# A change to a kernel

A Trainium2 kernel in raw Bass. Each change is traced through the code before it is run; then its result is given, and at the end why.

## The inputs

From the reference program:

~~~python
kernel_name = 'mk_xattn_ffn_d2_seqx_r8_4615c4'
~~~

The reference program's inputs, by name, type and shape:

~~~text
x: float32 [64, 128, 128]
ctx_768: float32 [64, 77, 96]
mask_BxS2_bf1: bool [64, 77]
L0_xattn_Wq: float32 [128, 128]
L0_xattn_Wk: float32 [96, 128]
L0_xattn_Wv: float32 [96, 128]
L0_xattn_Wo: float32 [128, 128]
L0_ffn_wf: float32 [128, 128]
L0_ffn_uf: float32 [128, 128]
L0_ffn_bf: float32 [128]
L0_ffn_wi: float32 [128, 128]
L0_ffn_ui: float32 [128, 128]
L0_ffn_bi: float32 [128]
L0_ffn_wc: float32 [128, 128]
L0_ffn_uc: float32 [128, 128]
L0_ffn_bc: float32 [128]
L0_ffn_wo: float32 [128, 128]
L0_ffn_uo: float32 [128, 128]
L0_ffn_bo: float32 [128]
L0_ffn_in_c: float32 [128]
L1_xattn_W_d2v: float32 [128, 96]
L1_xattn_b_d2v: float32 [128]
L1_xattn_W_img: float32 [128, 128]
L1_xattn_b_img: float32 [128]
L1_xattn_W_txt: float32 [128, 128]
L1_xattn_b_txt: float32 [128]
L1_xattn_W_att0: float32 [64, 128]
L1_xattn_b_att0: float32 [64]
L1_xattn_W_att1: float32 [64, 128]
L1_xattn_b_att1: float32 [64]
L1_xattn_W_f1: float32 [512, 256]
L1_xattn_b_f1: float32 [512]
L1_xattn_W_f2: float32 [128, 512]
L1_xattn_b_f2: float32 [128]
L1_ffn_rms_w: float32 [128]
L1_ffn_gate_w: float32 [8, 128]
L1_ffn_W1: float32 [8, 128, 512]
L1_ffn_b1: float32 [8, 512]
L1_ffn_W2: float32 [8, 512, 128]
L1_ffn_b2: float32 [8, 128]
~~~

## The kernel

This version passes the check below. Parts that the changes do not touch are left out, as marked.

~~~python
from contextlib import ExitStack
import numpy as np
import concourse.bass as bass
from concourse import mybir
P = 128
B, S, D = 64, 128, 128
M, CD = 77, 96
H, HD = 16, 8
Q = 4
F = 512
E = 8
NT = B * S
NC = B * M
# ... lines 14 to 16 left out
G4 = 4
NG = B // G4
# ... lines 19 to 21 left out
RW = D + 4
MEAN, SCORE, TOKEN, RSTD = range(4)
MAGIC = 12582912.0
# ... lines 25 to 31 left out
AX = mybir.AxisListType
# ... lines 33 to 35 left out
def batches(eng, depth, body, count=B, unroll=2):
    lo = -(-depth // unroll) * unroll
    turns = (count - lo) // unroll
    for i in range(lo):
        body(i, i % unroll, lambda n, i=i: 0 <= i - n < count)
    with eng.Fori(0, turns) as turn:
        for u in range(unroll):
            body(turn * unroll + (lo + u), u, lambda n: True)
    for i in range(lo + turns * unroll, count + depth - 1):
        body(i, i % unroll, lambda n, i=i: 0 <= i - n < count)
def wait(eng, sem, value):
    if isinstance(value, int) and value <= 0:
        return
    eng.wait_ge(sem, value)
C_ID, C_KM, C_VM, C_TRI, C_IOTA, C_INV, C_T = 0, 128, 144, 656, 784, 792, 800
# ... lines 51 to 74 left out
def xattn_ffn_kernel(nc, a, out):
    with ExitStack() as ctx:
# ... lines 77 to 80 left out
        psum = ctx.enter_context(nc.psum_tensor("psum", [P, 8, 512], F32))
        ps = [psum[:, n, :] for n in range(8)]
        X = sb("X", [P, B, RW])
# ... lines 84 to 86 left out
        ident = cst[:, C_ID:C_ID + P]
        kT = sb("kT", [P, NC])
        qimg = sb("qimg", [P, NC], BF16)
# ... lines 90 to 99 left out
        bcol = sb("bcol", [P, 16])
# ... lines 101 to 105 left out
        identb = sb("identb", [P, P], BF16)
# ... lines 107 to 112 left out
        ternd = {"d2v": tern[0:CD, 0:128], "img": tern[:, 128:256], "txt": tern[:, 256:384],
# ... lines 114 to 118 left out
        AMAX, AALL, IS, INV, K_TMP, EPS5, EPS6, NHALF, K_TXT, K_A0, K_A1, S_IMG, K_F1, K_H, K_F2 = \
# ... lines 120 to 122 left out
        def col(n, rows=P):
            return sc[0:rows, n:n + 1]
# ... lines 125 to 146 left out
        with nc.Block() as block:
            @block.sync
            def _(sp):
# ... lines 150 to 152 left out
                for b in range(0, B, 16):
                    sp.dma_start(X[:, b:b + 16, 0:D], a["x"][b * S:(b + 16) * S, :]
                                 .rearrange("(b s) d -> s b d", s=S)).then_inc(s_x, 16)
# ... lines 156 to 165 left out
            def _(act):
# ... lines 167 to 170 left out
                act.dma_start(bcol[:], a["bcol"]).then_inc(s_load, 16)
# ... lines 172 to 174 left out
                act.activation(warm[:], bcol[:, 0:1], ACT.Exp).then_inc(s_act, 1)
                for n, name in enumerate(STREAMS):
# ... lines 177 to 179 left out
                    with act.Fori(0, NCH // 2) as turn:
                        for u in range(2):
                            act.wait_ge(s_prod, turn * 2 + (n * NCH + u + 1))
                            act.activation(
                                dst[:, bass.ds((turn * 2 + u) * CH, CH)], ps[u][:, 0:CH],
                                ACT.Identity, bias=bcol[:, n - 1:n] if n else 0.0,
                                scale=col(K_TMP) if n else 1.0).then_inc(s_bank, 1)
# ... lines 187 to 202 left out
            def _(pe):
# ... lines 204 to 206 left out
                for n, (name, w) in enumerate((("kT", WK[0:CD]), ("vis", ternd["d2v"]),
# ... lines 208 to 211 left out
                    with pe.Fori(0, NCH // 2) as turn:
                        for u in range(2):
                            pe.wait_ge(s_bank, turn * 2 + (n * NCH + u + 1))
                            pe.matmul(ps[u][:, 0:CH], w, src[:, bass.ds((turn * 2 + u) * CH, CH)],
                                      start=True, stop=True).then_inc(s_prod, 1)
                    if n == 0:
                        for b in range(B):
# ... lines 219 to 221 left out
                            mm = pe.matmul(ps[2 + g % 2][0:M, j * D:(j + 1) * D],
                                           ctxT[:, b * M:(b + 1) * M], WV[0:CD], start=True, stop=True)
                            if j == G4 - 1:
                                mm.then_inc(s_vprod, 1)
            @block.vector
            def _(dve):
# ... lines 228 to 234 left out
                dve.tensor_reduce(col(AMAX, CD), ctxT, AX.X, ALU.max,
                                  apply_absolute_value=True).then_inc(s_allin, 1)
# ... lines 237 to 251 left out
                dve.tensor_copy(identb[:], ident).then_inc(s_wred, 1)
# ... lines 253 to 284 left out
                for n in (1, 2):
                    dve.wait_ge(s_bank, 2 + (n + 1) * NCH)
                    dve.tensor_reduce(col(AMAX), work[:, 0:NC], AX.X, ALU.max,
                                      apply_absolute_value=True).then_inc(s_allin, 1)
# ... lines 289 to 305 left out
        qT = [sb(f"qT{n}", [P, S]) for n in range(2)]
# ... lines 307 to 319 left out
        QW = Q * M
# ... lines 321 to 333 left out
        with nc.Block() as block:
            @block.vector
            def _(dve):
# ... lines 337 to 345 left out
                def body(i, par, live):
                    b0, b1, b2, b3, b4, b5, b6 = (i - n for n in range(7))
                    odd = 1 - par
                    def peaks(q):
                        dve.wait_ge(e["score"], b2 * 4 + (q + 1))
                        wait(dve, e["sub"], b2 * 4 + (q - 3))
                        s4 = bank_s[q % 2][:, 0:QW].rearrange("p (g m) -> p g m", g=Q)
                        dve.tensor_reduce(peak[:, q, :], s4, AX.X, ALU.max).then_inc(e["peak"], 1)
                    def less(q):
                        dve.wait_ge(e["peak"], b2 * 4 + (q + 1))
                        if q == 0:
                            wait(dve, e["pt"], b2 * 4 - 4)
                        s4 = bank_s[q % 2][:, 0:QW].rearrange("p (g m) -> p g m", g=Q)
                        dve.tensor_tensor(
                            prob[par][:, q * QW:(q + 1) * QW].rearrange("p (g m) -> p g m", g=Q),
                            s4, peak[:, q, :, None].to_broadcast([P, Q, M]), ALU.subtract
                            ).then_inc(e["sub"], 1)
                    if live(2):
                        peaks(0)
                    if live(1):
                        dve.wait_ge(e["rs1"], b1 + 1)
                        wait(dve, e["xnp"], b1 - 1)
                        dve.tensor_scalar(xn[odd][:], row(b1), mom1[odd][:, 0:1], rs1[odd][:],
                                          ALU.subtract, ALU.mult).then_inc(e["xn"], 1)
# ... lines 370 to 372 left out
                    if live(5):
                        dve.wait_ge(e["rs2"], b5 + 1)
                        wait(dve, e["x1p"], b5)
                        dve.tensor_scalar(x1n[:], row(b5), mom2[odd][:, 0:1], rs2[odd][:],
                                          ALU.subtract, ALU.mult).then_inc(e["x1n"], 1)
                    if live(2):
                        less(1)
                    if live(4):
# ... lines 381 to 383 left out
                        dve.tensor_tensor(attT[:], bank_o[:, 0:S], rrep[:], ALU.mult
                                          ).then_inc(e["att"], 1)
                    if live(3):
                        dve.wait_ge(e["exp"], b3 * 2 + 2)
                        wait(dve, e["rtot"], b3)
                        dve.tensor_reduce(
                            total[:].rearrange("p (g q) -> p q g", q=Q),
                            prob[odd][:, 0:H * M].rearrange("p (q g m) -> p q g m", q=Q, g=Q),
                            AX.X, ALU.add).then_inc(e["total"], 1)
# ... lines 393 to 409 left out
                    if live(6):
                        dve.wait_ge(e["mix"], b6 * 2 + (2 + MIX0))
                        dve.scalar_tensor_tensor(out=state[:], in0=keep[:], scalar=0.5,
                                                 in1=fresh[:], op0=ALU.mult, op1=ALU.add
                                                 ).then_inc(e["state"], 1)
                    if live(2):
                        peaks(2)
# ... lines 417 to 421 left out
                    if live(2):
                        less(2)
                        peaks(3)
# ... lines 425 to 429 left out
                    if live(2):
                        less(3)
# ... lines 432 to 440 left out
                batches(dve, 7, body)
            @block.scalar
            def _(act):
                act.activation(warm[:], bcol[:, 0:1], ACT.Exp).then_inc(s_act, 1)
                def body(i, par, live):
                    b1, b2, b3, b4, b5, b6 = (i - n for n in range(1, 7))
                    odd = 1 - par
                    def turned(q):
                        act.wait_ge(e["pt"], b3 * 4 + (q + 1))
                        wait(act, e["pv"], b3 * 4 + (q - 1))
                        act.copy(pts[q % 2][:], bank_t[q % 2][:]).then_inc(e["pte"], 1)
                    def exponentials(half):
                        act.wait_ge(e["sub"], b2 * 4 + (2 * half + 2))
                        part = prob[par][:, 2 * half * QW:(2 * half + 2) * QW]
                        act.activation(part, part, ACT.Exp).then_inc(e["exp"], 1)
                    if live(4):
                        act.wait_ge(e["rp"], b4 + 1)
                        wait(act, e["att"], b4)
                        act.copy(rrep[:], bank_w[:, 0:128]).then_inc(e["rrep"], 1)
                    if live(3):
                        turned(0)
                        turned(1)
                    if live(6):
                        act.wait_ge(e["gates"], b6 + 1)
                        wait(act, e["mix"], b6 * 2 + 3)
                        act.activation(gate[:], bank_g[:, 0:384].rearrange("p (g s) -> p g s", g=3),
                                       ACT.Tanh).then_inc(e["tanh"], 1)
                        act.copy(HX[:, cols(b6)], bank_g[:, 384:512]).then_inc(e["hx"], 1)
                    if live(1):
                        act.wait_ge(e["xnp"], b1 + 1)
                        wait(act, e["qp"], b1)
                        act.copy(xnT[:], bank_x[:, 0:128]).then_inc(e["xnT"], 1)
                    if live(2):
                        exponentials(0)
                    if live(3):
                        turned(2)
                    if live(5):
# ... lines 478 to 490 stand in the diff
                        act.wait_ge(e["rtot"], b3 + 1)
                        wait(act, e["rp"], b3)
                        act.copy(rwide[:], rtot[:, :, None].to_broadcast([P, H, HD])
                                 ).then_inc(e["rwide"], 1)
                batches(act, 7, body)
            @block.gpsimd
            def _(pool):
                def body(i, par, live):
                    b0, b1, b2, b3, b4 = (i - n for n in range(5))
                    odd = 1 - par
                    if live(1):
                        wait(pool, e["score"], b1 * 4 - 4)
                        pool.tensor_tensor(
                            kblk[odd].rearrange("p (h m) -> p h m", m=M),
                            kT[:, None, bass.ds(b1 * M, M)].to_broadcast([P, H, M]),
                            cst[:, C_KM:C_KM + H, None].to_broadcast([P, H, M]), ALU.mult
                            ).then_inc(e["kb"], 1)
                    if live(2):
                        wait(pool, e["pv"], b2 * 4 - 4)
                        pool.tensor_tensor(
                            vm[par][0:M], V[:, None, cols(b2)].to_broadcast([M, Q, D]),
                            cst[0:M, C_VM:C_VM + Q * D].rearrange("p (q d) -> p q d", q=Q), ALU.mult
                            ).then_inc(e["vm"], 1)
                    if live(4):
                        pool.wait_ge(e["mom2"], b4 + 1)
                        wait(pool, e["rs2"], b4)
                        pool.tensor_tensor(ve2[:], mom2[par][:, 1:2], col(EPS5), ALU.add
# ... lines 518 to 522 left out
                    if live(0):
                        pool.wait_ge(e["mom1"], b0 + 1)
                        wait(pool, e["rs1"], b0)
                        pool.tensor_tensor(ve1[:], mom1[par][:, 1:2], col(EPS5), ALU.add
# ... lines 527 to 531 left out
                batches(pool, 7, body)
            @block.tensor
            def _(pe):
                def body(i, par, live):
                    b1, b2, b3, b4, b5, b6 = (i - n for n in range(1, 7))
                    odd = 1 - par
                    def scores(q):
                        bank = bank_s[q % 2][:, 0:QW]
                        wait(pe, e["sub"], b2 * 4 + (q - 1))
                        pe.matmul(bank.rearrange("p (g m) -> p g m", g=Q), onesb[:],
                                  maskneg[:, None, bass.ds(b2 * M, M)].to_broadcast([P, Q, M]),
                                  start=True, stop=False)
                        pe.matmul(bank, qT[par][:], kblk[par][:, q * QW:(q + 1) * QW],
                                  start=False, stop=True).then_inc(e["score"], 1)
                    def turn(q):
                        wait(pe, e["pte"], b3 * 4 + (q - 1))
                        for g in range(Q):
                            at = (Q * q + g) * M
                            mm = pe.transpose(bank_t[q % 2][:, g * S:(g + 1) * S],
                                              prob[odd][:, at:at + P], ident)
                        mm.then_inc(e["pt"], 1)
                    def values(q):
                        pe.wait_ge(e["pte"], b3 * 4 + (q + 1))
                        for g in range(Q):
                            mm = pe.matmul(bank_o[32 * g:32 * g + 32, 0:S],
                                           vm[odd][:, q, 32 * g:32 * g + 32],
                                           pts[q % 2][:, g * S:(g + 1) * S],
                                           start=(q == 0), stop=(q == Q - 1))
                        mm.then_inc(e["pv"], 1)
# ... lines 561 to 570 left out
                    if live(6):
# ... lines 572 to 583 left out
                        for n, w in enumerate((UF, UI, UC)):
                            mm = pe.matmul(bank_g[:, n * S:(n + 1) * S], w, state[:], start=False,
                                           stop=(n == 2), skip_group_check=True)
                        mm.then_inc(e["gates"], 1)
# ... lines 588 to 591 left out
                    if live(4):
                        pe.wait_ge(e["att"], b4 + 1)
                        pe.matmul(bank_w[:, 128:256], attT[:], WO, start=True, stop=True
                                  ).then_inc(e["wo"], 1)
                    if live(1):
# ... lines 597 to 599 left out
                        pe.transpose(bank_x[:, 0:128], xn[odd][:], ident).then_inc(e["xnp"], 1)
                    if live(3):
                        wait(pe, e["att"], b3)
# ... lines 603 to 609 left out
                    if live(5):
# ... lines 611 to 616 left out
                        pe.transpose(bank_x[:, 256:384], x1n[:], ident).then_inc(e["x1p"], 1)
# ... lines 618 to 621 left out
                    if live(1):
# ... lines 623 to 625 left out
                        pe.matmul(bank_x[:, 128:256], WQ, xnT[:], start=True, stop=True
                                  ).then_inc(e["qp"], 1)
# ... lines 628 to 631 left out
        GW = G4 * D
# ... lines 633 to 637 left out
        mags = sb("mags", [P, NG])
        f = {n: sem("f_" + n) for n in "cf cfin pre tanh x2 stat mom ve rs shift ln mag".split()}
        def group(t, g):
            return t[:, bass.ds(g * GW, GW)]
        def four(ap):
            return ap.rearrange("p (j d) -> p j d", j=G4)
        with nc.Block() as block:
# ... lines 645 to 648 left out
            def _(dve):
# ... lines 650 to 653 left out
                def body(i, par, live):
                    odd = 1 - par
# ... lines 656 to 659 left out
                    if live(1):
# ... lines 661 to 669 left out
                        for j in range(G4):
                            dve.sem_inc(s_tick, 1)
                            dve.bn_aggr(mom3[odd][:, j, :], stat3[:, j, :]).then_inc(f["mom"], 1)
# ... lines 673 to 679 left out
                    if live(4):
                        g = i - 4
                        dve.wait_ge(f["ln"], g + 1)
                        dve.tensor_reduce(mags[:, bass.ds(g, 1)], group(R3, g), AX.X, ALU.max,
                                          apply_absolute_value=True).then_inc(f["mag"], 1)
                batches(dve, 5, body, NG)
                dve.wait_ge(f["mag"], NG)
                dve.tensor_reduce(col(AMAX), mags[:], AX.X, ALU.max).then_inc(s_allin, 1)
                quantum(dve, 4)
                dlink(dve, dve.tensor_tensor(col(K_TXT), col(IS), col(WS + 2), ALU.mult))
            @block.scalar
            def _(act):
                act.activation(warm[:], bcol[:, 0:1], ACT.Exp).then_inc(s_act, 1)
                def body(i, par, live):
                    if live(0):
                        act.wait_ge(f["pre"], i + 1)
                        act.activation(group(HX, i), group(HX, i), ACT.Tanh).then_inc(f["tanh"], 1)
                    if live(3):
                        g = i - 3
                        act.wait_ge(f["shift"], g + 1)
                        for j in range(G4):
                            ins = act.activation(
                                R3[:, bass.ds((g * G4 + j) * D, D)], row(g * G4 + j),
                                ACT.Identity, bias=shift3[1 - par][:, j:j + 1],
                                scale=rs3[1 - par][:, j:j + 1])
                        ins.then_inc(f["ln"], 1)
                batches(act, 5, body, NG)
            @block.gpsimd
            def _(pool):
                def body(i, par, live):
                    if live(0):
                        pool.wait_ge(f["tanh"], i + 1)
                        pool.tensor_tensor(rows4(i), rows4(i), four(group(HX, i)), ALU.add
                                           ).then_inc(f["x2"], 1)
                    if live(2):
# ... lines 715 to 717 left out
                        pool.tensor_tensor(ve3[:], mom3[par][:, :, 1], col(EPS5).to_broadcast([P, G4]),
                                           ALU.add).then_inc(f["ve"], 1)
# ... lines 720 to 723 left out
                batches(pool, 5, body, NG)
                pool.wait_ge(s_allin, 4)
                pool.partition_all_reduce(col(AALL), col(AMAX), P, RMAX).then_inc(s_allout, 1)
        FT = R2
        MW = G4 * M
        EW = MW + (P - M) + 1
        ISE = float(D) ** -0.5
        used = {"work": 0, "kT": 0, "maskneg": 0}
        room = {"work": work[:], "kT": kT[:], "maskneg": maskneg[:].bitcast(F32)}
        def lend(width, dt=F32):
            words = -(-width * 2 // 4) if dt == BF16 else width
            for name, tile in room.items():
                at = used[name]
                if at + words <= tile.shape[1]:
                    used[name] += words
                    t = tile[:, at:at + words]
                    return t.bitcast(dt)[:, 0:width] if dt != F32 else t
            raise AssertionError("no room")
        tq = lend(GW)
        qx = [lend(GW, BF16) for n in range(2)]
        qxT = lend(GW, BF16)
        fus = [[lend(GW) for n in range(4)], [vm[n][:].rearrange("p q d -> p (q d)") for n in range(2)]
               + [pts[n][:] for n in range(2)]]
        kx = [lend(MW) for n in range(2)]
        kp = [lend(2 * GW).rearrange("p (t c) -> p t c", t=2) for n in range(2)]
        p3 = [[lend(EW) for t in range(2)] for n in range(2)]
        p3T = [lend(GW) for n in range(2)]
        mx = [sb(f"mx{n}", [P, G4]) for n in range(2)]
# ... lines 752 to 757 stand in the diff
            for l in LAY:
                h[n + l] = sem("h_" + n + l)
        with nc.Block() as block:
            @block.vector
            def _(dve):
                for n in range(2):
                    dlink(dve, dve.memset(kp[n], 0.0))
                    for t in range(2):
# ... lines 766 to 783 stand in the diff
                    dve.wait_ge(h["sum" + L], g + 1)
                    wait(dve, h["norm" + L], g)
                    dve.reciprocal(rc[l][:], sm[l][:]).then_inc(h["rec" + L], 1)
                    dve.wait_ge(h["rec" + L], g + 1)
                    dve.scalar_tensor_tensor(
# ... lines 789 to 955 stand in the diff
        qavg = lend(B, BF16)
        tq = [lend(GW) for n in range(2)]
        hpk = lend(NG * 4)
        hm = lend(4)
        f1w = ternd["f1"].rearrange("p (k n) -> p k n", k=2)
        f2w = ternd["f2"].rearrange("p (k n) -> p k n", k=4)
        m = {n: sem("m_" + n) for n in "qavg tq qf f1 peak b2 blank fill".split()}
        blank = sb("blank", [P, RW])
        sorted_rows = nc.dram_tensor("sorted_rows", (SORTED, RW), F32, kind="Internal").ap()
        def hidden(pe, bank, g, c):
            pe.matmul(bank, f1w[:, 0, c * P:(c + 1) * P], group(qf, g), start=True, stop=False)
            return pe.matmul(four(bank), f1w[:, 1, c * P:(c + 1) * P],
                             qavg[:, bass.ds(g * G4, G4), None].to_broadcast([P, G4, S]),
                             start=False, stop=True)
        with nc.Block() as block:
            @block.sync
            def _(sp):
                sp.wait_ge(m["blank"], 2)
                sp.dma_start(sorted_rows.rearrange("(p k) w -> p k w", p=P),
                             blank[:, None, :].to_broadcast([P, SORTED // P, RW])
                             ).then_inc(m["fill"], 16)
                sp.wait_ge(m["fill"], 16)
            @block.vector
            def _(dve):
                dlink(dve, dve.tensor_reduce(hm[:, 0:1], mags[:], AX.X, ALU.max))
                dlink(dve, dve.tensor_reduce(hm[:, 1:2], avgT[:], AX.X, ALU.max,
                                             apply_absolute_value=True))
# ... lines 983 to 985 left out
                dlink(dve, dve.tensor_scalar(avgT[:], avgT[:], col(INV), MAGIC, ALU.mult, ALU.add))
                dve.tensor_scalar(qavg, avgT[:], MAGIC, None, ALU.subtract).then_inc(m["qavg"], 1)
                def body(i, par, live):
                    if live(0):
                        dve.wait_ge(m["tq"], i + 1)
                        dve.tensor_scalar(group(qf, i), tq[par], MAGIC, None, ALU.subtract
                                          ).then_inc(m["qf"], 1)
                    if live(1):
                        g = i - 1
                        dve.wait_ge(m["f1"], g + 1)
                        dve.tensor_reduce(hpk[:, bass.ds(g * 4, 4)],
                                          psum[:, 4 * (1 - par):4 * (1 - par) + 4, :], AX.X, ALU.max
                                          ).then_inc(m["peak"], 1)
                batches(dve, 2, body, NG)
                dve.wait_ge(m["peak"], NG)
                dlink(dve, dve.tensor_reduce(hm, hpk.rearrange("p (g c) -> p c g", c=4), AX.X, ALU.max))
                dlink(dve, dve.scalar_tensor_tensor(out=hm, in0=hm, scalar=col(K_F1),
                                                    in1=bcol[:, 5:9], op0=ALU.mult, op1=ALU.add))
                dlink(dve, dve.tensor_reduce(hm[:, 0:1], hm, AX.X, ALU.max))
# ... lines 1005 to 1008 left out
                dlink(dve, dve.tensor_scalar(sc[:, B_F1:B_F1 + 4], bcol[:, 5:9], col(INV), None,
                                             ALU.mult))
            @block.scalar
            def _(act):
                act.wait_ge(m["qavg"], 1)
                def body(i, par, live):
                    if live(0):
                        wait(act, m["qf"], i - 1)
                        act.activation(tq[par], group(FT, i), ACT.Copy, bias=MAGIC, scale=col(INV)
                                       ).then_inc(m["tq"], 1)
                batches(act, 2, body, NG)
            @block.gpsimd
            def _(pool):
                pool.wait_ge(s_allin, 5)
                pool.partition_all_reduce(col(AALL), col(AMAX), P, RMAX).then_inc(s_allout, 1)
                with pool.Fori(0, NG) as g:
                    pool.tensor_tensor(rows4(g), rows4(g), brep[:, 1:2, :].to_broadcast([P, G4, D]),
                                       ALU.add).then_inc(m["b2"], 1)
# ... lines 1027 to 1034 left out
            def _(pe):
                pe.wait_ge(m["qavg"], 1)
                def body(i, par, live):
                    if live(1):
# ... lines 1039 to 1041 left out
                        for c in range(4):
                            mm = hidden(pe, ps[4 * (1 - par) + c], g, c)
                        mm.then_inc(m["f1"], 1)
# ... lines 1045 to 1066 left out
        with nc.Block() as block:
# ... lines 1068 to 1076 left out
            def _(dve):
                dve.wait_ge(x["gw"], 16)
                dve.tensor_scalar(gw[:], gw[:], bcol[:, 10:11], None, ALU.mult).then_inc(x["gw"], 1)
                def body(i, par, live):
                    g1, g2, g3, g4 = (i - n for n in range(1, 5))
                    if live(3):
                        dve.wait_ge(x["rs"], g3 + 1)
                        dve.wait_ge(x["mean"], g3 + 1)
                        wait(dve, x["xp"], g3)
                        for j in range(G4):
                            dve.tensor_scalar(xs[:, j * D:(j + 1) * D], row(g3 * G4 + j),
                                              extra(MEAN, g3)[:, j:j + 1], extra(RSTD, g3)[:, j:j + 1],
                                              ALU.subtract, ALU.mult).then_inc(x["xs"], 1)
                    if live(1):
                        dve.wait_ge(x["f2"], g1 + 1)
# ... lines 1092 to 1094 left out
                    if live(2):
                        dve.wait_ge(x["x3"], g2 + 1)
                        wait(dve, x["mom"], g2 * G4)
                        for j in range(G4):
                            dve.sem_inc(s_tick, 1)
                            dve.bn_stats(stat4[:, j, :], row(g2 * G4 + j)).then_inc(x["stat"], 1)
                        dve.wait_ge(x["stat"], g2 * G4 + G4)
                        wait(dve, x["ms"], g2)
                        wait(dve, x["mean"], g2)
# ... lines 1104 to 1106 left out
                        dve.wait_ge(x["mom"], g2 * G4 + G4)
                        wait(dve, x["rs"], g2)
                        dve.tensor_scalar(ms2[:], mom4[:, :, 1], 1.0 + 1e-6, 1e-11, ALU.mult, ALU.add
                                          ).then_inc(x["ms"], 1)
                        dve.tensor_copy(extra(MEAN, g2), mom4[:, :, 0]).then_inc(x["mean"], 1)
                    if live(0):
                        wait(dve, x["f2"], i - 1)
                        for c in range(4):
                            dve.wait_ge(x["relu"], i * 4 + (c + 1))
                            dve.tensor_scalar(qh[par][:, c, :], relu[c], MAGIC, MAGIC, ALU.add,
                                              ALU.subtract).then_inc(x["qh"], 1)
                    if live(4):
                        dve.wait_ge(x["gate"], g4 + 1)
# ... lines 1120 to 1124 left out
            def _(act):
                def body(i, par, live):
                    g3 = i - 3
                    if live(0):
                        for c in range(4):
                            act.wait_ge(x["f1"], i * 4 + (c + 1))
                            wait(act, x["qh"], i * 4 + (c - 3))
                            act.activation(relu[c], ps[c], ACT.Relu, scale=col(K_H),
                                           bias=col(B_F1 + c)).then_inc(x["relu"], 1)
                    if live(3):
                        act.wait_ge(x["xp"], g3 + 1)
                        wait(act, x["gate"], g3)
                        act.copy(xsT, ps[5]).then_inc(x["xsT"], 1)
                batches(act, 5, body, NG)
            @block.gpsimd
            def _(pool):
                def body(i, par, live):
                    g2 = i - 2
                    if live(2):
                        pool.wait_ge(x["ms"], g2 + 1)
# ... lines 1145 to 1148 left out
            def _(pe):
                pe.wait_ge(x["gw"], 17)
                def body(i, par, live):
                    g1, g3 = i - 1, i - 3
# ... lines 1153 to 1156 left out
                    if live(3):
                        pe.wait_ge(x["xs"], g3 * G4 + G4)
                        wait(pe, x["xsT"], g3)
                        for j in range(G4):
                            mm = pe.transpose(ps[5][:, j * S:(j + 1) * S], xs[:, j * D:(j + 1) * D],
                                              ident)
                        mm.then_inc(x["xp"], 1)
                    if live(1):
                        pe.wait_ge(x["qh"], g1 * 4 + 4)
                        wait(pe, x["x3"], g1)
                        for j in range(G4):
                            for c in range(4):
                                mm = pe.matmul(ps[4][:, j * D:(j + 1) * D],
                                               qh[1 - par][:, c, j * S:(j + 1) * S], f2w[:, c, :],
                                               start=(c == 0), stop=(c == 3))
                        mm.then_inc(x["f2"], 1)
                    if live(3):
                        pe.wait_ge(x["xsT"], g3 + 1)
                        wait(pe, x["logit"], g3)
                        for j in range(G4):
                            mm = pe.matmul(ps[6][:, j * E:(j + 1) * E], xsT[:, j * S:(j + 1) * S],
                                           gw[:], start=True, stop=True)
                        mm.then_inc(x["gate"], 1)
# ... lines 1180 to 1184 left out
        pe_, choice, count, thr, before = (lend(EB) for n in range(5))
# ... lines 1186 to 1201 left out
        o = {n: sem("o_" + n) for n in "bias parts rows sub exp oh count pos sorted".split()}
        with nc.Block() as block:
            @block.sync
            def _(sp):
                sp.dma_start(be[:, 0:F], a["b1"]).then_inc(o["bias"], 16)
                sp.dma_start(be[:, F:F + D], a["b2"]).then_inc(o["bias"], 16)
# ... lines 1208 to 1214 left out
            def _(dve):
                wide = lambda t: t[:, None, :].to_broadcast([P, E, B])
                dlink(dve, dve.tensor_reduce(best, logit[:].rearrange("p e b -> p b e"), AX.X, ALU.max))
                dve.tensor_tensor(logit[:], logit[:], wide(best), ALU.subtract).then_inc(o["sub"], 1)
# ... lines 1219 to 1269 left out
                dve.wait_ge(o["bias"], 32)
# ... lines 1271 to 1278 left out
            def _(act):
                act.activation(warm[:], bcol[:, 0:1], ACT.Exp).then_inc(s_act, 1)
                act.wait_ge(o["sub"], 1)
# ... lines 1282 to 1288 left out
            def _(pool):
                pool.wait_ge(o["pos"], 1)
                for b in range(B):
                    pool.indirect_dma_start(sorted_rows[:], bass.IndirectOffsetOnAxis(
                        posi[:, b:b + 1], 0), X[:, b, :], None).then_inc(o["sorted"], 16)
# ... lines 1294 to 1307 left out
        def pairs(i, ph, n=0):
# ... lines 1309 to 1311 left out
        with nc.Block() as block:
# ... lines 1313 to 1324 left out
            def _(dve):
                def body(i, ph, live):
                    g4, g5, odd = i - 4, i - 5, (ph + 1) % 2
                    if live(4):
                        dve.wait_ge(e["tanh"], g4 + 1)
                        wait(dve, e["w2"], g4 - 1)
# ... lines 1331 to 1333 left out
                    if live(5):
                        r = srow[(ph + 3) % SLOTS]
                        dve.wait_ge(e["w2"], g5 + 1)
                        wait(dve, e["put%d" % odd], pairs(g5 - 4, odd))
# ... lines 1338 to 1350 left out
            def _(act):
                act.activation(warm[:], bcol[:, 0:1], ACT.Tanh).then_inc(s_act, 1)
                def body(i, ph, live):
                    g1, g2, g4, odd = i - 1, i - 2, i - 4, (ph + 1) % 2
# ... lines 1355 to 1369 left out
            def _(pe):
                def body(i, ph, live):
                    g1, g2, g3, g5, odd = i - 1, i - 2, i - 3, i - 5, (ph + 1) % 2
                    if live(5):
# ... lines 1374 to 1378 left out
                        for c in range(4):
                            mm = pe.matmul(y, hT6[odd][:, c * P:(c + 1) * P],
# ... lines 1381 to 1391 left out
                    if live(3):
                        pe.wait_ge(e["u"], g3 + 1)
                        wait(pe, e["h"], g3 - 1)
                        for c in range(4):
                            mm = pe.transpose(ps[2 + odd][:, c * P:(c + 1) * P],
# ... lines 1397 to 1404 left out
            def _(pool):
                def body(i, ph, live):
                    if live(5):
                        g5, odd = i - 5, (ph + 1) % 2
# ... lines 1409 to 1459 left out
~~~

## The check

Each version is built for the chip and then run in the instruction-level simulator with its race detector on. The run must end, and the outputs must be finite and agree with the reference within bounds. A version can fail by a data race, a semaphore race, a deadlock, NaN or inf, wrong values, a read of memory that it has not written, or a refusal by the build. The simulator fills memory that was never written with NaN and refuses most reads of bytes that still belong to an earlier tile.

## Change 1, to the kernel above

~~~diff
--- before.py
+++ after.py
@@ -478,13 +478,13 @@
                         act.wait_ge(e["x1p"], b5 + 1)
                         wait(act, e["gates"], b5)
                         act.copy(x1nT[:], bank_x[:, 256:384]).then_inc(e["x1nT"], 1)
+                    if live(3):
+                        turned(3)
                     if live(1):
                         act.wait_ge(e["qp"], b1 + 1)
                         wait(act, e["score"], b1 * 4 - 4)
                         act.activation(qT[odd][:], bank_x[:, 128:256], ACT.Copy, scale=QSCALE
                                        ).then_inc(e["q"], 1)
-                    if live(3):
-                        turned(3)
                     if live(2):
                         exponentials(1)
                     if live(3):
@@ -752,6 +752,8 @@
         sm = [sb(f"sm{n}", [P, G4]) for n in range(2)]
         rc = [sb(f"rc{n}", [P, G4]) for n in range(2)]
         b01 = sb("b01", [P, 2])
+        scored = ps[3][:, 0:MW], ps[7][:, 0:MW]
+        valued = ps[6], ps[1]
         LAY = ("a", "b")
         h = {n: sem("h_" + n) for n in "tq qx qp qT fp fused done mag".split()}
         for n in "kp_ kx kv_ kv score peak sub exp sum rec norm pt pte out add".split():
@@ -766,18 +768,20 @@
                         dlink(dve, dve.memset(p3[n][t][:, MW:EW], 0.0))
                 dlink(dve, dve.tensor_scalar(b01[:], bcol[:, 3:5], 0.1, None, ALU.mult))
                 dve.memset(sm[0][:], 0.0).then_inc(h["done"], 1)
-                def softmax(l, g, ph):
-                    L, p = LAY[l], p3[l][ph % 2][:, 0:MW].rearrange("p (j m) -> p j m", m=M)
-                    s4 = ps[3][:, 0:MW].rearrange("p (j m) -> p j m", m=M)
+                def peaks(l, g):
+                    L, s4 = LAY[l], scored[l].rearrange("p (j m) -> p j m", m=M)
                     dve.wait_ge(h["score" + L], g + 1)
                     wait(dve, h["sub" + L], g)
                     dve.tensor_reduce(mx[l][:], s4, AX.X, ALU.max).then_inc(h["peak" + L], 1)
+                def less(l, g, par):
+                    L, s4 = LAY[l], scored[l].rearrange("p (j m) -> p j m", m=M)
+                    p = p3[l][par][:, 0:MW].rearrange("p (j m) -> p j m", m=M)
                     dve.wait_ge(h["peak" + L], g + 1)
                     wait(dve, h["pt" + L], g - 1)
                     dve.tensor_tensor(p, s4, mx[l][:, :, None].to_broadcast([P, G4, M]), ALU.subtract
                                       ).then_inc(h["sub" + L], 1)
-                def normalise(l, g, ph):
-                    L, p = LAY[l], p3[l][ph % 2][:, 0:MW].rearrange("p (j m) -> p j m", m=M)
+                def normalise(l, g, par):
+                    L, p = LAY[l], p3[l][par][:, 0:MW].rearrange("p (j m) -> p j m", m=M)
                     dve.wait_ge(h["exp" + L], g + 1)
                     wait(dve, h["rec" + L], g)
                     dve.tensor_reduce(sm[l][:], p, AX.X, ALU.add).then_inc(h["sum" + L], 1)
@@ -789,167 +793,180 @@
                         out=p, in0=p, scalar=0.1, in1=rc[l][:, :, None].to_broadcast([P, G4, M]),
                         op0=ALU.mult, op1=ALU.mult).then_inc(h["norm" + L], 1)
                 def body(i, ph, live):
-                    g0, g1, g2, g3, g4, g5 = (i - n for n in range(6))
+                    g0, g2, g4, g5, g7 = (i - n for n in (0, 2, 4, 5, 7))
+                    par, odd = ph % 2, (ph + 1) % 2
+                    if live(4):
+                        dve.wait_ge(h["outa"], g4 + 1)
+                        wait(dve, h["addb"], g4 - 3)
+                        dve.scalar_tensor_tensor(out=fus[1][ph], in0=valued[0], scalar=b01[:, 0:1],
+                                                 in1=fus[0][ph], op0=ALU.add, op1=ALU.add
+                                                 ).then_inc(h["adda"], 1)
+                    if live(2):
+                        peaks(0, g2)
+                    if live(5):
+                        peaks(1, g5)
+                    if live(2):
+                        less(0, g2, par)
+                    if live(5):
+                        less(1, g5, odd)
+                    if live(7):
+                        dve.wait_ge(h["outb"], g7 + 1)
+                        dve.scalar_tensor_tensor(out=group(FT, g7), in0=valued[1],
+                                                 scalar=b01[:, 1:2], in1=fus[1][(ph + 1) % 4],
+                                                 op0=ALU.add, op1=ALU.add).then_inc(h["addb"], 1)
                     if live(0):
                         dve.wait_ge(h["tq"], g0 + 1)
                         wait(dve, h["qp"], g0 - 1)
-                        dve.tensor_scalar(qx[ph % 2], tq, MAGIC, None, ALU.subtract
-                                          ).then_inc(h["qx"], 1)
-                    if live(2):
-                        softmax(0, g2, ph)
-                    if live(4):
-                        softmax(1, g4, ph)
-                    if live(3):
-                        dve.wait_ge(h["outa"], g3 + 1)
-                        wait(dve, h["adda"], g3 - 3)
-                        wait(dve, h["addb"], g3 - 3)
-                        dve.scalar_tensor_tensor(out=fus[1][(ph + 1) % 4], in0=ps[6][:],
-                                                 scalar=b01[:, 0:1], in1=fus[0][(ph + 1) % 4],
-                                                 op0=ALU.add, op1=ALU.add).then_inc(h["adda"], 1)
+                        dve.tensor_scalar(qx[par], tq, MAGIC, None, ALU.subtract).then_inc(h["qx"], 1)
+                    if live(2):
+                        normalise(0, g2, par)
+                    if live(7):
+                        dve.wait_ge(h["addb"], g7 + 1)
+                        dve.tensor_reduce(mags[:, bass.ds(g7, 1)], group(FT, g7), AX.X, ALU.max,
+                                          apply_absolute_value=True).then_inc(h["mag"], 1)
                     if live(5):
-                        dve.wait_ge(h["outb"], g5 + 1)
-                        dve.scalar_tensor_tensor(out=group(FT, g5), in0=ps[6][:],
-                                                 scalar=b01[:, 1:2], in1=fus[1][(ph + 3) % 4],
-                                                 op0=ALU.add, op1=ALU.add).then_inc(h["addb"], 1)
-                    if live(2):
-                        normalise(0, g2, ph)
-                    if live(4):
-                        normalise(1, g4, ph)
-                    if live(5):
-                        dve.wait_ge(h["addb"], g5 + 1)
-                        dve.tensor_reduce(mags[:, bass.ds(g5, 1)], group(FT, g5), AX.X, ALU.max,
-                                          apply_absolute_value=True).then_inc(h["mag"], 1)
-                batches(dve, 6, body, NG, 4)
+                        normalise(1, g5, odd)
+                batches(dve, 8, body, NG, 4)
             @block.scalar
             def _(act):
                 act.activation(warm[:], bcol[:, 0:1], ACT.Exp).then_inc(s_act, 1)
                 act.wait_ge(h["done"], 1)
-                def keys(l, g, ph):
+                def keys(l, g):
                     L = LAY[l]
                     act.wait_ge(h["kp_" + L], g + 1)
                     wait(act, h["score" + L], g)
                     act.activation(kx[l], ps[2][:, 0:MW], ACT.Identity,
                                    bias=bcol[:, 3 + l:4 + l], scale=col(K_A[l])
                                    ).then_inc(h["kx" + L], 1)
+                def weighed(l, g, par):
+                    L = LAY[l]
                     act.wait_ge(h["kv_" + L], g + 1)
                     wait(act, h["out" + L], g - 1)
-                    act.activation(kp[l][0:M, ph % 2, :], ps[4][0:M, :], ACT.Copy,
+                    act.activation(kp[l][0:M, par, :], ps[4][0:M, :], ACT.Copy,
                                    scale=col(K_A[l], M)).then_inc(h["kv" + L], 1)
-                def exponential(l, g, ph):
-                    L, p = LAY[l], p3[l][ph % 2][:, 0:MW]
+                def exponential(l, g, par):
+                    L, p = LAY[l], p3[l][par][:, 0:MW]
                     act.wait_ge(h["sub" + L], g + 1)
                     act.activation(p, p, ACT.Exp, scale=ISE).then_inc(h["exp" + L], 1)
-                def turned(l, g, ph):
+                def turned(l, g):
                     L = LAY[l]
                     act.wait_ge(h["pt" + L], g + 1)
                     wait(act, h["out" + L], g)
                     act.copy(p3T[l], ps[5][:]).then_inc(h["pte" + L], 1)
                 def body(i, ph, live):
-                    g0, g1, g2, g3, g4, g5 = (i - n for n in range(6))
-                    if live(1):
-                        act.wait_ge(h["qp"], g1 + 1)
-                        wait(act, h["fp"], g1)
-                        act.copy(qxT, ps[0][:].bitcast(BF16)[:, 0:GW]).then_inc(h["qT"], 1)
-                        act.wait_ge(h["fp"], g1 + 1)
-                        wait(act, h["adda"], g1 - 3)
-                        act.activation(fus[0][(ph + 3) % 4], ps[1][:], ACT.Identity,
-                                       bias=bcol[:, 2:3], scale=col(K_TXT)).then_inc(h["fused"], 1)
+                    g0, g1, g2, g3, g4, g5, g6 = (i - n for n in range(7))
+                    par, odd = ph % 2, (ph + 1) % 2
                     if live(0):
                         wait(act, h["qx"], g0)
                         act.activation(tq, group(R3, g0), ACT.Copy, bias=MAGIC, scale=col(INV)
                                        ).then_inc(h["tq"], 1)
-                    if live(2):
-                        keys(0, g2, ph)
-                    if live(3):
-                        turned(0, g3, ph)
+                    if live(3):
+                        turned(0, g3)
+                    if live(1):
+                        act.wait_ge(h["qp"], g1 + 1)
+                        wait(act, h["fp"], g1)
+                        act.copy(qxT, ps[0][:].bitcast(BF16)[:, 0:GW]).then_inc(h["qT"], 1)
+                        keys(0, g1)
+                    if live(2):
+                        exponential(0, g2, par)
+                        weighed(0, g2, par)
+                    if live(5):
+                        exponential(1, g5, odd)
+                    if live(6):
+                        turned(1, g6)
                     if live(4):
-                        keys(1, g4, ph)
+                        keys(1, g4)
                     if live(5):
-                        turned(1, g5, ph)
-                    if live(2):
-                        exponential(0, g2, ph)
-                    if live(4):
-                        exponential(1, g4, ph)
-                batches(act, 6, body, NG, 4)
+                        weighed(1, g5, odd)
+                    if live(1):
+                        act.wait_ge(h["fp"], g1 + 1)
+                        wait(act, h["adda"], g1 - 3)
+                        act.activation(fus[0][(ph + 3) % 4], ps[0][:], ACT.Identity,
+                                       bias=bcol[:, 2:3], scale=col(K_TXT)).then_inc(h["fused"], 1)
+                batches(act, 8, body, NG, 4)
             @block.tensor
             def _(pe):
                 pe.wait_ge(h["done"], 1)
                 tb = ps[0][:].bitcast(BF16)
                 def keys(l, g):
-                    L, w = LAY[l], ternd["att" + str(l)]
-                    pe.matmul(ps[2][:, 0:MW], w, qimg[:, bass.ds(g * MW, MW)], start=True, stop=True
-                              ).then_inc(h["kp_" + L], 1)
+                    pe.matmul(ps[2][:, 0:MW], ternd["att" + str(l)], qimg[:, bass.ds(g * MW, MW)],
+                              start=True, stop=True).then_inc(h["kp_" + LAY[l]], 1)
+                def weighed(l, g):
                     for j in range(G4):
                         mm = pe.matmul(ps[4][0:M, j * D:(j + 1) * D],
-                                       qimg[:, bass.ds((g * G4 + j) * M, M)], w, start=True, stop=True)
-                    mm.then_inc(h["kv_" + L], 1)
+                                       qimg[:, bass.ds((g * G4 + j) * M, M)], ternd["att" + str(l)],
+                                       start=True, stop=True)
+                    mm.then_inc(h["kv_" + LAY[l]], 1)
                 def scores(l, g, ph):
                     L = LAY[l]
                     pe.wait_ge(h["kx" + L], g + 1)
+                    wait(pe, h["sub" + L], g)
                     for j in range(G4):
-                        mm = pe.matmul(ps[3][:, j * M:(j + 1) * M], fus[l][ph][:, j * S:(j + 1) * S],
+                        mm = pe.matmul(scored[l][:, j * M:(j + 1) * M],
+                                       fus[l][ph][:, j * S:(j + 1) * S],
                                        kx[l][:, j * M:(j + 1) * M], start=True, stop=True)
                     mm.then_inc(h["score" + L], 1)
-                def turn(l, g, ph):
+                def turn(l, g, par):
                     L = LAY[l]
                     pe.wait_ge(h["norm" + L], g + 1)
                     for j in range(G4):
                         mm = pe.transpose(ps[5][:, j * S:(j + 1) * S],
-                                          p3[l][ph % 2][:, j * M:j * M + P], ident)
+                                          p3[l][par][:, j * M:j * M + P], ident)
                     mm.then_inc(h["pt" + L], 1)
-                def values(l, g, ph):
+                def values(l, g, par):
                     L = LAY[l]
                     pe.wait_ge(h["pte" + L], g + 1)
+                    pe.wait_ge(h["kv" + L], g + 1)
+                    wait(pe, h["add" + L], g)
                     for j in range(G4):
-                        mm = pe.matmul(ps[6][:, j * S:(j + 1) * S],
-                                       kp[l][:, ph % 2, j * D:(j + 1) * D],
+                        mm = pe.matmul(valued[l][:, j * S:(j + 1) * S],
+                                       kp[l][:, par, j * D:(j + 1) * D],
                                        p3T[l][:, j * S:(j + 1) * S], start=True, stop=True)
                     mm.then_inc(h["out" + L], 1)
                 def upto(n):
                     return min(n, NG) if isinstance(n, int) else n
                 def body(i, ph, live):
-                    g0, g1, g2, g3, g4, g5 = (i - n for n in range(6))
-                    if live(1):
-                        pe.wait_ge(h["qT"], g1 + 1)
+                    g0, g1, g2, g3, g4, g5, g6 = (i - n for n in range(7))
+                    par, odd = ph % 2, (ph + 1) % 2
+                    if live(2):
+                        pe.wait_ge(h["fused"], g2 + 1)
+                        scores(0, g2, (ph + 2) % 4)
+                    if live(5):
+                        pe.wait_ge(h["adda"], g5 + 1)
+                        scores(1, g5, (ph + 3) % 4)
+                    if live(3):
+                        wait(pe, h["pteb"], g3 - 3)
+                        turn(0, g3, odd)
+                    if live(1):
+                        pe.wait_ge(h["qx"], g1 + 1)
                         wait(pe, h["fused"], g1)
-                        pe.matmul(ps[1][:], ternd["txt"], qxT, start=True, stop=True
-                                  ).then_inc(h["fp"], 1)
-                    if live(0):
-                        pe.wait_ge(h["qx"], g0 + 1)
-                        wait(pe, h["qT"], g0)
                         for j in range(G4):
                             mm = pe.transpose(tb[:, j * S:(j + 1) * S],
-                                              qx[ph % 2][:, j * D:(j + 1) * D], identb[:])
+                                              qx[odd][:, j * D:(j + 1) * D], identb[:])
                         mm.then_inc(h["qp"], 1)
-                    if live(2):
-                        wait(pe, h["kvb"], g2 - 2)
-                        wait(pe, h["kxb"], g2 - 2)
-                        keys(0, g2)
-                    if live(3):
-                        wait(pe, h["pteb"], g3 - 2)
-                        turn(0, g3, (ph + 1) % 4)
-                    if live(2):
-                        pe.wait_ge(h["fused"], g2 + 1)
-                        wait(pe, h["subb"], g2 - 2)
-                        scores(0, g2, (ph + 2) % 4)
+                        wait(pe, h["kxb"], g1 - 3)
+                        keys(0, g1)
+                    if live(2):
+                        wait(pe, h["kvb"], g2 - 3)
+                        weighed(0, g2)
+                    if live(3):
+                        values(0, g3, odd)
+                    if live(6):
+                        pe.wait_ge(h["ptea"], upto(g6 + 4))
+                        turn(1, g6, par)
                     if live(4):
-                        pe.wait_ge(h["kxa"], upto(g4 + 3))
-                        pe.wait_ge(h["kva"], upto(g4 + 3))
+                        pe.wait_ge(h["kxa"], upto(g4 + 4))
                         keys(1, g4)
-                    if live(3):
-                        wait(pe, h["addb"], g3 - 2)
-                        values(0, g3, (ph + 1) % 4)
                     if live(5):
-                        pe.wait_ge(h["ptea"], upto(g5 + 3))
-                        turn(1, g5, (ph + 3) % 4)
-                    if live(4):
-                        pe.wait_ge(h["suba"], upto(g4 + 3))
-                        pe.wait_ge(h["adda"], g4 + 1)
-                        scores(1, g4, ph)
-                    if live(5):
-                        pe.wait_ge(h["adda"], upto(g5 + 3))
-                        values(1, g5, (ph + 3) % 4)
-                batches(pe, 6, body, NG, 4)
+                        pe.wait_ge(h["kva"], upto(g5 + 4))
+                        weighed(1, g5)
+                    if live(1):
+                        pe.wait_ge(h["qT"], g1 + 1)
+                        pe.matmul(ps[0][:], ternd["txt"], qxT, start=True, stop=True
+                                  ).then_inc(h["fp"], 1)
+                    if live(6):
+                        values(1, g6, par)
+                batches(pe, 8, body, NG, 4)
         for n in used:
             used[n] = 0
         qf = R3[:].bitcast(BF16)
~~~

### Trace

**Step 1. The diff, hunk by hunk.**
- 478: in the first loop's ACT body, `turned(3)` moves ahead of the `qT[odd]` activation. Touches `pts`, `bank_t`, `bank_x`, semaphores `pte`, `q`.
- 752: names `scored` (ps[3], ps[7]) and `valued` (ps[6], ps[1]).
- 766: `softmax` is split into `peaks` and `less`; `normalise` takes a parity.
- 789, DVE: new lags 0, 2, 4, 5, 7; depth 8.
- 789, ACT: `keys` is split into `keys` and `weighed`; layer 1 moves to lags 4, 5, 6; `fused` now reads ps[0] and goes last.
- 789, PE: same split; the txt matmul moves from ps[1] to ps[0]; the guards are rewritten.

**Step 2. Does the moved `turned(3)` close a cycle?** It waits `pt >= b3*4+4` and `pv >= b3*4+2`. `turn(3)` on PE waits `pte >= b3*4+2`, given by `turned(1)`, earlier on ACT; `values(1)` waits the same count. Neither needs `q` of b1. The printed consumer of qT is `scores`, reading `qT[par]` for b2, which is next trip's use of this trip's `q`. PE's placement of `turn(3)` is left out, but none of its printed waits lead to `q` of the same trip.

**Step 3. Did the old order protect bank_x?** Formerly `pte` number 4 came after the qT read of `bank_x[:, 128:256]`; now it comes before, so `values(3)` no longer implies that the read is finished. The next printed write into bank_x after `qp` is the next trip's `xnp` transpose. Its waits (597 to 599) and the start of the body (561 to 570) are left out. In the printed order `xnp` follows the left-out region, and `scores` must have `q` before reading qT; where that wait sits is unseen. This stays a small residual risk, not a finding.

**Step 4. Loop shape.** NG = 16, depth 8, unroll 4: lo = 8, turns = 2, so prologue 0..7, loop 8..15, drain 16..22. The last g7 is 22-7 = 15. In the loop i >= 8, so g7 >= 1 and every stage is live. `ph` equals i mod 4 because lo is a multiple of 4.

**Step 5. Slot indices.** `fus[0]`: `fused` writes `(ph+3)%4` for g1, scores read `(ph+2)%4` for g2, adda reads `ph` for g4: each is the group mod 4. `fus[1]`: adda writes `ph` for g4, scores read `(ph+3)%4` for g5, addb reads `(ph+1)%4` for g7: 1-5 = -4 and 1+(-1)... checked at i = 8, g5 = 3 gives slot 3, g7 = 1 gives slot 1. Parities: g0, g2, g6 use `par`; g3, g5, g1 use `odd`. All agree.

**Step 6. Reuse of fus.** adda for g4 overwrites the slot of g4-4 after `addb >= g4-3`, exactly that group's addb. That addb waited `outb`, which follows the PE score read. The removed self-wait on `adda` is covered by the same chain. `fused` for g1 waits `adda >= g1-3`, group g1-4, which waited `outa` after its scores. Both are ordered.

**Step 7. Bank ps[0], now carrying both transposes and the txt matmul.** For g1 PE waits `wait(pe, h["fused"], g1)`, so ACT has finished reading group g1-1. Transposes raise `qp`; ACT copies to qxT and raises `qT`; PE waits `h["qT"], g1 + 1` before the matmul into ps[0]; ACT waits `fp` before reading it. PE and ACT alternate strictly. qxT itself is rewritten after `fp >= g1`. The `start=True` matmul overwrites, and the 512 bf16 transposed columns are contiguous and even. No collision on this bank.

**Step 8. Bank ps[2], and ps[4] and ps[5] beside it.** At i = 10, `keys(0, 9)` waits `kxb >= 6`; trip 9 ran `keys(1, 5)`, the sixth. `keys(1, 6)` waits `kxa >= 10`, group 9. For ps[4], `weighed(0, 8)` waits `kvb >= 5`, group 4 from trip 9; `weighed(1, 5)` waits `kva >= 9`, group 8. For ps[5], `turn(0, 7)` waits `pteb >= 4`, group 3 from trip 9; `turn(1, 4)` waits `ptea >= 8`, group 7. At the end `upto` clamps at 16: i = 20, `keys` for g4 = 16 is dead; i = 19 waits `kxa >= 16`, reached at i = 16.

**Step 9. Banks ps[3], ps[7], ps[6], ps[1].** `scores` waits `sub >= g`, the last DVE read of that layer's bank. `values` waits `add >= g` for the same reason. ps[1] is no longer txt's bank, so layer 1 has it alone. Each matmul in them is its own start/stop group on disjoint columns, so the `first_mm` clearing that the Trainium skill's PSUM page describes has no open sum to lose.

**Step 10. Single and paired SBUF buffers.** kx: ACT waits `score >= g`. kp: `out >= g-1`, the group two back, matching two parities; `values` now waits `kv` itself. p3: `less` waits `pt >= g-1`, two back. p3T: `out >= g`. mx: `sub >= g`. tq: `qx >= g0`. qx: `qp >= g0-1`. The first reads of p3's tail reach column 3*77+128 = 359, inside EW = 360, cleared by the memset; kp's rows past M are zeroed before `done`.

**Step 11. Deadlock at a middle trip i = 10.** PE's first waits need `fused` of 8, `kxa` of 8, `adda` of 5, `kxb` of 5: all from trip 9. `turn(0, 7)` needs `norma` of 7, trip 9. `qx` of 9 is trip 9. `values(0, 7)` needs ACT's `turned(0, 7)` (second in its trip) and `adda` of 6 (first in DVE's trip, needing `outa` of 6 from PE's trip 9). ACT's `exponential(0, 8)` needs `less(0, 8)`, after `peaks(1, 5)`, whose scores PE issued at the start. `weighed(0, 8)` and `exponential(1, 5)` then proceed, and `turned(1, 4)` has PE's `turn(1, 4)`. ACT's `keys(1, 6)` has PE's matmul; PE's `weighed(1, 5)` has `kva` of 8. `values(1, 4)` has `pteb` of 4 and `addb` of 3, which needs `outb` of 3 from trip 9. No cycle.

**Step 12. First and last trips.** i = 4: `keys(1, 0)` waits `kxa >= 4`, and `keys(0, 3)` runs there. i = 6: `turn(1, 0)` waits `ptea >= 4`, and `turned(0, 3)` runs there. i = 22: only addb and mags of 15 run, with `outb` of 15 from i = 21.

**Step 13. Operands and semaphores.** Each DVE instruction has at most one PSUM tensor input, as the Trainium skill's PSUM page demands. Every `h` semaphore used is incremented by one engine, in queue order. No new SBUF is taken.

**Step 14. Weighing.** No printed fault was found. The riskiest new access is the txt matmul into ps[0] over the transposes, closed by `pe.wait_ge(h["qT"], g1 + 1)` and `wait(pe, h["fused"], g1)`. The remaining doubt is the unseen bank_x guard of step 3. The forecast is a pass.

Verdict before the run: it passes the check (chance of passing: 87 in 100).

### Result

The version failed with a data race.

~~~text
PsumBankConflict: PSUM bank conflict (core 0): PE WRITE(psum) and the earlier Activation READ(psum) both use PSUM bank 4, partitions 0-31, and nothing orders them: the earlier instruction is Activation instruction #1157 and engine PE is only synchronized with Activation instructions through #1156.
Prior Instruction I-4441 : ACT Activation wait:S[h_outb]>=12 out=[dt.float32@kT_set+512:[[4928, 77], [1, 512]]] in=[dt.float32@psum_set+2048:[[4096, 77], [1, 512]], 0, dt.float32@sc_set+42:[[64, 77], [1, 1]], 0] func=ActivationFunctionType.Copy  update:S[h_kvb]++1
Current Instruction I-5440 :  PE Matmult wait:S[h_kva]>=16 out=[dt.float32@psum_set+2048:[[4096, 77], [1, 128]]] in=[dt.bfloat16@tern_set+512:[[2176, 128], [1, 128]], dt.bfloat16@qimg_set+4312:[[4928, 128], [1, 77]]] start_tensor_calc=True stop_tensor_calc=True tile_size=(128, 128) tile_position=(0, 0) 
~~~

## Trying a fix

The write is `weighed(1, 14)` at i = 19: `kva` >= 16, and qimg offset 4312 = 56*77. The read is ACT's `weighed(1, 13)`: its `outb` >= 12 is g-1, and it raises `kvb` to 14. Both use ps[4]. In full trips `kva >= g5 + 4` names an ACT read queued after the previous trip's layer-1 read. In the drain `upto` holds it at 16. At i = 18 `ptea` >= 16 in `values(0, 15)` still covers the gap; at i = 19 PE has only `kxb` >= 15, the activation just before that read. `values(1, 13)` waits `kvb` >= 14 too late, after the write. The new order of `weighed` and `values` set this off; i = 20 repeats it. The repair must supply `kvb >= g5` before `weighed(1, g5)`. For ps[2] and ps[5], earlier `scores` and `values` waits supply the counterpart.

~~~diff
--- before.py
+++ after.py
@@ -960,4 +960,5 @@
                     if live(5):
                         pe.wait_ge(h["kva"], upto(g5 + 4))
+                        wait(pe, h["kvb"], g5)
                         weighed(1, g5)
                     if live(1):
~~~

`kvb >= g5` is the end of the preceding layer-1 read of ps[4], so both exposed writes, groups 14 and 15, are ordered. ACT raises that count in the trip before, from PE work already issued, so no cycle appears. The next `kvb` increment needs the matmuls behind the wait, so no semaphore race arises. At g5 = 0 the wait is skipped. No space is taken. A fault in later, unprinted parts is the remaining risk, and a small one. Chance of passing: 91 in 100.

The patched version passed the check.

The pass confirms that `wait(pe, h["kvb"], g5)` supplies the missing order; the patched version was not run on a chip. It cures the fault and gives up no part of the change. "The new order of `weighed` and `values` set this off" is false: before the change PE also issued `keys(1, g4)` ahead of `values(1, g5, ...)`. ACT's order changed. "In the drain" is exact only from i = 18.

## Why change 1 failed

The deciding rule is the one in the PSUM page of the Trainium skill: TensorE and ScalarE on one bank and quadrant must be ordered, since hardware does not arbitrate. Before the change ACT ran `turned(1, g5, ph)` after both copies of `keys(1, g4, ph)`, so the `pteb` wait in `values` covered ps[4]. The change put `turned(1, g6)` first. On a chip an overlap would raise `PSUM_COLLISION`, and an early matmul could overwrite unread values (not run).

The trace in hindsight. Step 8 went wrong. It proved ps[4] at i = 10 with "`weighed(1, 5)` waits `kva >= 9`, group 8", then treated the end as a question of liveness only: "At the end `upto` clamps at 16". It assumed that a satisfied wait still orders the bank once layer 0 has stopped.

Running i = 18 to 20 for ps[4] would have shown it. From i = 19 no layer 0 stage is live on PE or ACT, though DVE still runs `adda` of 15 in that trip, so nothing of layer 0 stands in for a wait on layer 1's own last read.

Step 12 looked at the drain only for progress, at i = 22. Step 14's "No printed fault was found" therefore fails. In step 5 the sum "1-5 = -4" is stray; the slots it ends with are right. The patched version adds the wait that step 8 took to be needless.

To carry over. Where two pipelined layers share a PSUM bank and one layer's writes are guarded by a clamped count of the other's progress, run the drain trips bank by bank from the first one in which the clamp lowers the count, and name the wait that covers the trailing layer's own previous read.
